# A change to a kernel

A Trainium2 kernel in raw Bass. Each change is traced through the code before it is run; then its result is given, and at the end why.

## The inputs

The reference program's inputs, by name, type and shape:

~~~text
x: float32 [128, 64, 128]
ctx_1024: float32 [128, 64, 128]
L0_xattn_Wq: float32 [128, 128]
L0_xattn_bq: float32 [128]
L0_xattn_Wk: float32 [128, 128]
L0_xattn_bk: float32 [128]
L0_xattn_Wv: float32 [128, 128]
L0_xattn_bv: float32 [128]
L0_xattn_Wo: float32 [128, 128]
L0_xattn_bo: float32 [128]
L0_ffn_weight: float32 [128, 128]
L0_ffn_bias: float32 [128]
L0_ffn_so_conv_w: float32 [32, 4]
L0_ffn_so_conv_b: float32 [32]
L0_ffn_so_gamma: float32 [32]
L0_ffn_so_beta: float32 [32]
L0_ffn_so_lin_w: float32 [128, 32]
L0_ffn_so_lin_b: float32 [128]
L0_ffn_si_conv_w: float32 [32, 4]
L0_ffn_si_conv_b: float32 [32]
L0_ffn_si_gamma: float32 [32]
L0_ffn_si_beta: float32 [32]
L0_ffn_si_lin_w: float32 [128, 32]
L0_ffn_si_lin_b: float32 [128]
~~~

## The kernel

This version passes the check below. Parts that the changes do not touch are left out, as marked.

~~~python
from contextlib import ExitStack
import numpy as np
import concourse.bass as bass
from concourse import mybir
F32 = mybir.dt.float32
BF16 = mybir.dt.bfloat16
ALU = mybir.AluOpType
ACT = mybir.ActivationFunctionType
AX = mybir.AxisListType
BATCH, SEQ, DIM, HEADS = 128, 64, 128, 16
DH = DIM // HEADS
PAIRS = 4
GROUPS = BATCH // (2 * PAIRS)
TILES = GROUPS * PAIRS
GTOK = PAIRS * 2 * SEQ
HALF = PAIRS * SEQ
PARTS = 3
RUNS = (3, 2, 1)
ROWS = sum(RUNS) * DH
KROWS = ROWS + 2
VW = DH + 1
GATES = DIM // 4
TOPK = 32
LN_EPS = 1e-5
BN_EPS = 1e-5
SCALE = float(1.0 / np.sqrt(DH).astype(np.float32))
PICKED = -3.0e38
PT_RING = 4
STACKS = 3
CTX_RING = 4
STACK = 16 * 2 * len(RUNS)
MAXES = 16 * 2
WRITES = 16 * 2
RESTS = 10
def spread(a, n):
    start = a * 64 + {3: 0, 2: 1, 1: 1 + 2 * 2 * DH}[n]
    return slice(start, start + 2 * (n * DH - 1) + 1, 2)
def wait(eng, sem, value):
    if value > 0:
        eng.wait_ge(sem, value)
def build(nc, x, ctxT, wq, wk, wv, wo, bqk, bv, bo, bf, ffn_w, conv, gate_cols, lin_w, ident, minus_rows, ones_row, out):
    with ExitStack() as ctx:
        def sb(name, shape, dt=F32):
            return ctx.enter_context(nc.sbuf_tensor(name, shape, dt))
        def ps(name, shape, dt=F32):
            return ctx.enter_context(nc.psum_tensor(name, shape, dt))
        def sem(name):
            return ctx.enter_context(nc.semaphore(name))
        xr = sb("xr", [128, TILES, DIM])
        x2n = [sb(f"x2n{s}", [128, PAIRS, DIM]) for s in range(2)]
        gates = sb("gates", [2 * GATES + 1, TILES * 128])
        stacks = [sb(f"stacks{s}", [128, 2, HEADS, HALF], BF16) for s in range(STACKS)]
        qst = [stacks[s][:, 0, :, :] for s in range(STACKS)]
        kst = [stacks[s][:, 1, :, :] for s in range(STACKS)]
# ... lines 55 to 57 left out
        q32 = sb("q32", [128, GTOK])
        k32 = sb("k32", [128, GTOK])
        q_rest = sb("q_rest", [128, GTOK])
        k_rest = sb("k_rest", [128, GTOK])
        q_parts = sb("q_parts", [128, PARTS, GTOK], BF16)
        k_parts = sb("k_parts", [128, PARTS, GTOK], BF16)
# ... lines 64 to 71 left out
        mT = sb("mT", [64, 2, 128], BF16)
        st1 = sb("st1", [128, PAIRS, 6])
        st2 = sb("st2", [128, PAIRS, 6])
        ag1 = sb("ag1", [128, PAIRS, 2])
        ag2 = sb("ag2", [128, PAIRS, 2])
        ve1 = sb("ve1", [128, PAIRS])
        ve2 = sb("ve2", [128, PAIRS])
        rs1 = sb("rs1", [128, PAIRS])
        rs2 = sb("rs2", [128, TILES])
        nm1 = sb("nm1", [128, PAIRS])
        nm2 = sb("nm2", [128, TILES])
        gate_st = sb("gate_st", [2 * GATES, GROUPS, 6])
# ... lines 84 to 106 left out
            gated_x.append(room[:, 2048:2560].rearrange("p (t c) -> p t c", t=PAIRS))
            full_s.append(room[:, 2560:3072].rearrange("p (t c) -> p t c", t=PAIRS))
            y_sb.append(room[:, 3072:3584].rearrange("p (t c) -> p t c", t=PAIRS))
        scratch = [nc.dram_tensor(f"scratch{s}", (2, 8, 128, HALF), BF16).ap() for s in range(2)]
        xsT = q32
        yin = k32[:, :].rearrange("q (p c) -> q p c", p=PAIRS)
        top_first = [sb(f"top_first{s}", [128, 2 * PAIRS, 8]) for s in range(2)]
# ... lines 114 to 123 left out
        ps_logits = [[b[:, :, :].rearrange("q h t -> q (h t)").rearrange("q (t c) -> q t c", t=2) for b in banks] for banks in (ps_row, ps_col)]
        pv_flat = ps_pv[:, 0:HEADS * 2 * VW]
        pv_view = pv_flat.rearrange("q (h a v) -> q h a v", a=2, v=VW)
        id_in, qk_in, rest_in, rows_in = sem("id_in"), sem("qk_in"), sem("rest_in"), sem("rows_in")
        x_in = [sem(f"x_in{s}") for s in range(4)]
        ctx_in = [sem(f"ctx_in{s}") for s in range(CTX_RING)]
        moved = [sem(f"moved{s}") for s in range(STACKS)]
        q_out = [sem(f"q_out{s}") for s in range(2)]
        k_out = [sem(f"k_out{s}") for s in range(2)]
        m_moved = [[sem(f"m_moved{h}{s}") for s in range(STACKS)] for h in range(2)]
        pe_xT, pe_q, pe_k, pe_v = sem("pe_xT"), sem("pe_q"), sem("pe_k"), sem("pe_v")
        pe_row, pe_col, pe_pv = sem("pe_row"), sem("pe_col"), sem("pe_pv")
# ... lines 136 to 139 left out
        act_ln2, act_x2T, act_conv, act_gelu = (sem(f"act_{n}") for n in ("ln2", "x2T", "conv", "gelu"))
        dve_st1, dve_ag1, dve_st2, dve_ag2 = (sem(f"dve_{n}") for n in ("st1", "ag1", "st2", "ag2"))
        dve_max, dve_mhi, dve_m = sem("dve_max"), sem("dve_mhi"), sem("dve_m")
        dve_den, dve_attn, dve_x1, dve_gate = (sem(f"dve_{n}") for n in ("den", "attn", "x1", "gate"))
        dve_split, dve_bias = sem("dve_split"), sem("dve_bias")
        gp_qsplit = sem("gp_qsplit")
        dve_half, dve_idb, dve_frame = sem("dve_half"), sem("dve_idb"), sem("dve_frame")
        dve_ksplit, dve_ab = sem("dve_ksplit"), sem("dve_ab")
        dve_ve1, dve_nm1, dve_ve2, dve_nm2 = (sem(f"dve_{n}") for n in ("ve1", "nm1", "ve2", "nm2"))
        gp_rs1, gp_rs2, gp_split, gp_xb, gp_bn = (sem(f"gp_{n}") for n in ("rs1", "rs2", "split", "xb", "bn"))
        p2_x2T, p2_lin, p2_full, p2_xsT, p2_yin = (sem(f"p2_{n}") for n in ("x2T", "lin", "full", "xsT", "yin"))
# ... lines 151 to 156 left out
        FIRST, LAST = -3, GROUPS + 2
        def there(g):
            return 0 <= g < GROUPS
        def tile(tensor, g):
            return tensor[:, PAIRS * g:PAIRS * (g + 1), :]
        def upto(n):
            return min(n, GROUPS)
        def slot(g):
            return g % STACKS
        def uses(g):
            return g // STACKS + 1
        block = ctx.enter_context(nc.Block())
        @block.sync
        def _(sp):
            def load_x(g):
                if g >= 4:
                    wait(sp, dve_ag1, g - 3)
                sp.dma_start(tile(xr, g), tile(x, g)).then_inc(x_in[g % 4], 16)
            def load_ctx(g):
                wait(sp, pe_v, g - CTX_RING + 1)
                sp.dma_start(cT[g % CTX_RING][:, :, :, :], ctxT[:, g]).then_inc(ctx_in[g % CTX_RING], 16)
            load_x(0)
            load_ctx(0)
            sp.dma_start(idf[:, :], ident).then_inc(id_in, 16)
            for g in (1, 2):
                load_x(g)
                load_ctx(g)
            for dst, src in ((wv_sb, wv), (wo_sb, wo), (bv_wide, bv), (bo_row, bo), (conv_sb, conv), (gcol, gate_cols),
                             (wf_sb, ffn_w), (lin_sb, lin_w), (bf_row, bf)):
                sp.dma_start(dst[:, :], src).then_inc(rest_in, 16)
            sp.dma_start(gates[2 * GATES:2 * GATES + 1, :], ones_row).then_inc(rest_in, 16)
            for a in range(2):
                for s in range(STACKS):
                    sp.dma_start(kst[s][a * 64 + ROWS:a * 64 + KROWS, :, :].rearrange("r h t -> r (h t)"), minus_rows).then_inc(rows_in, 16)
            def write_parts(g, parts, first, done):
                s = g % 2
                if parts is k_parts:
                    wait(sp, dve_ksplit, 4)
                    wait(sp, gp_split, 4 * g)
                else:
                    wait(sp, dve_split, 4 * min(g + 1, 2))
                    wait(sp, gp_qsplit, 4 * (g - 1))
                if g >= 2:
                    wait(sp, moved[slot(g - 2)], STACK * uses(g - 2))
                for a in range(2):
                    sp.dma_start(scratch[s][a, first:first + PARTS].rearrange("n c t -> c n t"),
                                 parts[:, :, a * HALF:(a + 1) * HALF]).then_inc(done[s], 16)
            def stack(g):
                s, d = g % 2, slot(g)
                wait(sp, k_out[s], WRITES * (g // 2 + 1))
                wait(sp, q_out[s], WRITES * (g // 2 + 1))
                wait(sp, pe_col, 8 * (g - STACKS + 1))
                for n in RUNS:
                    for a in range(2):
                        if n == 1:
                            src = scratch[s][a, 0:2 * PARTS:2 * PARTS - 1]
                            src = src.rearrange("k (i h) t -> i k (h t)", h=HEADS)
                        else:
                            step = 2 * PARTS - n
                            src = scratch[s][a, 0:2 * step].rearrange("(k n) (i h) t -> k n i h t", k=2, h=HEADS)[:, 0:n]
                            src = src.rearrange("k n i h t -> (n i) k (h t)")
                        sp.dma_start(stacks[d][spread(a, n), :, :, :].rearrange("r k h t -> r k (h t)"), src).then_inc(moved[d], 16)
            def maxima(g, hp):
                wait(sp, act_mT, 2 * g + hp + 1)
                wait(sp, pe_col, 8 * (g - STACKS + 1))
                for a in range(2):
                    rows = slice(a * 64 + ROWS, a * 64 + KROWS)
                    sp.dma_start(qst[slot(g)][rows, :, hp * 128:(hp + 1) * 128],
                                 mT[a * 2 * HEADS:(a + 1) * 2 * HEADS, hp, :]).then_inc(m_moved[hp][slot(g)], 16)
            for t in range(FIRST, LAST + 1):
                if 3 <= t + 3 < GROUPS:
                    load_ctx(t + 3)
# ... lines 229 to 239 left out
            for g in range(GROUPS):
                if g < GROUPS - 1:
                    wait(sp, g2_sum, 4 * g + 4)
                else:
                    sp.wait_ge(d2_out, 4)
                sp.dma_start(tile(out, g), y_sb[g % 2][:, :, :]).then_inc(out_done[g % 2], 16)
            for s in range(2):
                sp.wait_ge(out_done[s], 16 * GROUPS // 2)
        @block.tensor
        def _(pe):
            def key_side(g, hp, j):
                s = slot(g)
                if j == 0:
                    wait(pe, m_moved[hp][s], MAXES * uses(g))
                if g < STACKS and hp == 0 and j == 0:
                    pe.wait_ge(rows_in, 16 * 2 * STACKS)
                wait(pe, act_exp, 8 * g + 4 * hp + 2 * j)
                for hh in range(HEADS // 2):
                    h = j * (HEADS // 2) + hh
                    for pp, a in ((0, 0), (1, 1), (1, 0), (0, 1)):
                        rows = slice(a * 64, a * 64 + KROWS)
                        cols = slice((2 * hp + pp) * SEQ, (2 * hp + pp + 1) * SEQ)
                        mm = pe.matmul(ps_col[a][pp * SEQ:(pp + 1) * SEQ, hh, :], kst[s][rows, h, cols], qst[s][rows, h, cols],
                                       start=True, stop=True)
                        if hh == HEADS // 2 - 1 and pp != a:
                            mm.then_inc(pe_col, 1)
            def values(g, hp, j):
                s = g % 2
# ... lines 268 to 278 left out
            def turn_attn(g, hp):
                wait(pe, dve_attn, 2 * g + hp + 1)
                wait(pe, dve_x1, 2 * g + hp)
                for a in range(2):
                    mm = pe.transpose(ps_mix[:, a * 128:(a + 1) * 128], attn[:, hp, a, :], idf[:, :])
                mm.then_inc(pe_attnT, 1)
            def out_proj(g, hp):
                wait(pe, act_attnT, 2 * g + hp + 1)
                for pp in range(2):
                    mm = pe.matmul(ps_mix[:, pp * DIM:(pp + 1) * DIM], attnT[:, hp, pp, :], wo_sb[:, :],
                                   start=True, stop=True)
                mm.then_inc(pe_out, 1)
            def query_side(g, hp, j):
                s = slot(g)
                if hp == 0 and j == 0:
                    wait(pe, moved[s], STACK * uses(g))
                wait(pe, dve_max, 8 * g + 4 * hp + 2 * j)
                for hh in range(HEADS // 2):
                    h = j * (HEADS // 2) + hh
                    for pp, a in ((0, 0), (1, 1), (1, 0), (0, 1)):
                        rows = slice(a * 64, a * 64 + ROWS)
                        cols = slice((2 * hp + pp) * SEQ, (2 * hp + pp + 1) * SEQ)
                        mm = pe.matmul(ps_row[a][pp * SEQ:(pp + 1) * SEQ, hh, :], qst[s][rows, h, cols], kst[s][rows, h, cols],
                                       start=True, stop=True)
                        if hh == HEADS // 2 - 1 and pp != a:
                            mm.then_inc(pe_row, 1)
            def turn_max(g, hp):
                wait(pe, dve_m, 2 * g + hp + 1)
                if hp == 0:
                    wait(pe, act_x2T, g - 2)
                else:
                    wait(pe, act_xT, upto(g + 4))
                pe.transpose(ps_turn[0:64, 0:64].bitcast(BF16), m_parts[:, hp, :, :, :].rearrange("q a x h -> q (a x h)"),
                             idb[:, :]).then_inc(pe_mT, 1)
            def keys(g):
                wait(pe, ctx_in[g % CTX_RING], 16 * (g // CTX_RING + 1))
                wait(pe, act_q, g)
                wait(pe, act_v, g - 2)
                wait(pe, act_conv, g - 5)
                pe.matmul(ps_proj[:, :], wk_sb[:, :], cT[g % CTX_RING][:, :, :, :].rearrange("c a p m -> c (a p m)"),
                          start=True, stop=True).then_inc(pe_k, 1)
            def queries(g):
                wait(pe, act_xT, g + 1)
                wait(pe, act_k, g + 1)
                pe.matmul(ps_proj[:, :], wq_sb[:, :], xnT[:, :, :, :].rearrange("c a p s -> c (a p s)"),
                          start=True, stop=True).then_inc(pe_q, 1)
            def values_in(g):
                wait(pe, act_q, upto(g + 3))
                for x in range(PAIRS):
                    a, hp = x // 2, x % 2
                    mm = pe.matmul(ps_proj[:, x * DIM:(x + 1) * DIM],
                                   cT[g % CTX_RING][:, a, 2 * hp:2 * hp + 2, :].rearrange("c p m -> c (p m)"), wv_sb[:, :],
                                   start=True, stop=True)
                mm.then_inc(pe_v, 1)
            def turn_x2(g):
                wait(pe, act_ln2, g + 1)
                wait(pe, act_mT, min(2 * g + 6, 2 * GROUPS))
                for p in range(PAIRS):
                    mm = pe.transpose(ps_turn[:, p * 128:(p + 1) * 128], x2n[g % 2][:, p, :], idf[:, :])
                mm.then_inc(pe_x2T, 1)
            def convolve(g):
                wait(pe, act_x2T, g + 1)
                wait(pe, act_v, upto(g + 4))
                wait(pe, act_conv, g)
                pe.matmul(ps_proj[0:2 * GATES, :], conv_sb[:, :], x2T[:, :], start=True, stop=True).then_inc(pe_conv, 1)
            def turn_x(g):
                wait(pe, act_ln1, g + 1)
                wait(pe, act_xT, g)
                wait(pe, act_mT, 2 * (g - 3) + 1)
                for p in range(PAIRS):
                    mm = pe.transpose(ps_turn[:, p * 128:(p + 1) * 128], xn[g % 2][:, p, :], idf[:, :])
                mm.then_inc(pe_xT, 1)
# ... lines 351 to 469 left out
        def _(act):
            def exp_half(g, b):
                wait(act, pe_col, 8 * g + b + 1)
                wait(act, pe_pv, 4 * g + (b - PT_RING) // 2 + 1)
                act.activation(pT[:, b % PT_RING, :, :], ps_col[b % 2][:, :, :], ACT.Exp, scale=SCALE).then_inc(act_exp, 1)
            def norm(g, dst, rs, nm, first):
                for p in range(PAIRS):
                    n = first + p
                    ins = act.activation(dst[:, p, :], xr[:, PAIRS * g + p, :], ACT.Identity, bias=nm[:, n:n + 1], scale=rs[:, n:n + 1])
                return ins
            def keys_out(g):
                wait(act, pe_k, g + 1)
                wait(act, dve_ksplit, 4 * min(g, 1))
                wait(act, gp_split, 4 * (g - 1))
                act.activation(k32[:, :], ps_proj[:, :], ACT.Identity, bias=bqk_sb[:, 1:2]).then_inc(act_k, 1)
            def queries_out(g):
                wait(act, pe_q, g + 1)
                wait(act, dve_split, 4 * min(g, 2))
                wait(act, gp_qsplit, 4 * (g - 2))
                act.activation(q32[:, :], ps_proj[:, :], ACT.Identity, bias=bqk_sb[:, 0:1]).then_inc(act_q, 1)
            def values_out(g):
                s = g % 2
                wait(act, pe_v, g + 1)
                wait(act, pe_pv, 4 * (g - 1))
                if g == 0:
                    act.wait_ge(dve_frame, 4)
                for half in range(2):
                    rows = slice(half * SEQ, (half + 1) * SEQ)
                    ins = act.activation(vx[s][rows, :, :, half * VW:half * VW + DH],
                                         ps_proj[rows, :].rearrange("k (p h i) -> k p h i", p=PAIRS, i=DH), ACT.Copy)
                ins.then_inc(act_v, 1)
            def max_out(g, hp):
                wait(act, pe_mT, 2 * g + hp + 1)
                if g >= 1:
                    wait(act, m_moved[hp][slot(g - 1)], MAXES * uses(g - 1))
                act.activation(mT[:, hp, :], ps_turn[0:64, 0:64].bitcast(BF16), ACT.Copy).then_inc(act_mT, 1)
            def attn_out(g, hp):
                wait(act, pe_attnT, 2 * g + hp + 1)
                act.activation(attnT[:, hp, :, :].rearrange("d p m -> d (p m)"), ps_mix[:, 0:256], ACT.Copy).then_inc(act_attnT, 1)
            for dst, src in ((wk_sb, wk), (bqk_sb, bqk), (wq_sb, wq)):
                act.dma_start(dst[:, :], src).then_inc(qk_in, 16)
            act.wait_ge(dve_half, 2)
            act.activation(nothing[:, 1:2], nothing[:, 0:1], ACT.Identity)
            act.wait_ge(qk_in, 48)
            keys_out(0)
            for t in range(FIRST, LAST + 1):
# ... lines 516 to 567 left out
            def again(g):
                wait(act, pe_x2T, GROUPS)
                wait(act, p2_x2T, g - 1)
                wait(act, g2_xs, g - 1)
                norm(g, x2n[g % 2], rs2, nm2, PAIRS * g).then_inc(a2_x2, 1)
# ... lines 573 to 584 left out
                    def left(p, gate):
                        part = picked[s][:, p, gate * DIM:(gate + 1) * DIM]
                        n = 2 * p + gate
                        return act.activation(part, part, ACT.Exp, bias=neg_max[s][:, n:n + 1])
# ... lines 589 to 647 left out
        def _(dve):
            def stats(g, st, ag, st_sem, ag_sem, used, used_count):
                wait(dve, ag_sem, g)
                for p in range(PAIRS):
                    ins = dve.bn_stats(st[:, p, :], xr[:, PAIRS * g + p, :])
                ins.then_inc(st_sem, 1)
                wait(dve, used, used_count)
                wait(dve, st_sem, g + 1)
                for p in range(PAIRS):
                    ins = dve.bn_aggr(ag[:, p, :], st[:, p, :])
                ins.then_inc(ag_sem, 1)
            def row_max(g, b):
                wait(dve, pe_row, 8 * g + b + 1)
                hp, j, a = b // 4, (b // 2) % 2, b % 2
                if b % 4 == 0:
                    wait(dve, dve_m, 2 * (g - 1) + hp + 1)
                dve.tensor_reduce(m32[:, hp, a, j * (HEADS // 2):(j + 1) * (HEADS // 2)], ps_row[a][:, :, :],
                                  AX.X, ALU.max).then_inc(dve_max, 1)
            def max_parts(g, hp):
                wait(dve, dve_max, 8 * g + 4 * hp + 4)
                wait(dve, pe_mT, 2 * (g - 1) + hp + 1)
                dve.tensor_copy(m_parts[:, hp, :, 0, :], m32[:, hp, :, :]).then_inc(dve_mhi, 1)
                wait(dve, dve_mhi, 2 * g + hp + 1)
                dve.tensor_tensor(m_parts[:, hp, :, 1, :], m32[:, hp, :, :], m_parts[:, hp, :, 0, :],
                                  ALU.subtract).then_inc(dve_m, 1)
            def normalise(g, hp):
                wait(dve, pe_pv, 4 * g + 2 * hp + 2)
                wait(dve, dve_attn, 2 * (g - 1) + hp + 1)
                dve.reciprocal(den[:, hp, :, :], pv_view[:, :, :, DH]).then_inc(dve_den, 1)
                wait(dve, pe_attnT, 2 * (g - 1) + hp + 1)
                wait(dve, dve_den, 2 * g + hp + 1)
                for a in range(2):
                    ins = dve.tensor_tensor(attn[:, hp, a, :].rearrange("q (h i) -> q h i", i=DH), pv_view[:, :, a, 0:DH],
                                            den[:, hp, :, a].unsqueeze(2).broadcast_to([128, HEADS, DH]), ALU.mult)
                ins.then_inc(dve_attn, 1)
            def residual(g, hp):
                wait(dve, pe_out, 2 * g + hp + 1)
                wait(dve, gp_xb, g + 1)
                part = xr[:, PAIRS * g + 2 * hp:PAIRS * g + 2 * hp + 2, :]
                dve.tensor_tensor(part, part, ps_mix[:, 0:2 * DIM].rearrange("q (p c) -> q p c", p=2), ALU.add).then_inc(dve_x1, 1)
            def split_queries(g):
                wait(dve, act_q, g + 1)
                if g >= 1:
                    wait(dve, q_out[(g - 1) % 2], WRITES * ((g - 1) // 2 + 1))
                wait(dve, dve_split, 4 * g)
                dve.tensor_copy(q_parts[:, 0, :], q32[:, :]).then_inc(dve_split, 1)
                wait(dve, dve_split, 4 * g + 1)
                dve.tensor_tensor(q_rest[:, :], q32[:, :], q_parts[:, 0, :], ALU.subtract).then_inc(dve_split, 1)
                wait(dve, dve_split, 4 * g + 2)
                dve.tensor_copy(q_parts[:, 1, :], q_rest[:, :]).then_inc(dve_split, 1)
                wait(dve, dve_split, 4 * g + 3)
                dve.tensor_tensor(q_parts[:, 2, :], q_rest[:, :], q_parts[:, 1, :], ALU.subtract).then_inc(dve_split, 1)
            def split_first_keys():
                dve.wait_ge(act_k, 1)
                dve.tensor_copy(k_parts[:, 2, :], k32[:, :]).then_inc(dve_ksplit, 1)
                dve.wait_ge(dve_ksplit, 1)
                dve.tensor_tensor(k_rest[:, :], k32[:, :], k_parts[:, 2, :], ALU.subtract).then_inc(dve_ksplit, 1)
                dve.wait_ge(dve_ksplit, 2)
                dve.tensor_copy(k_parts[:, 1, :], k_rest[:, :]).then_inc(dve_ksplit, 1)
                dve.wait_ge(dve_ksplit, 3)
                dve.tensor_tensor(k_parts[:, 0, :], k_rest[:, :], k_parts[:, 1, :], ALU.subtract).then_inc(dve_ksplit, 1)
            def urgent_rstd(g, ag, ve, rs, nm, ready, added, powered, done):
                wait(dve, ready, g + 1)
                dve.tensor_scalar(ve[:, :], ag[:, :, 1], LN_EPS, None, ALU.add).then_inc(added, 1)
                wait(dve, powered, 4 * g + 4)
                dve.scalar_tensor_tensor(nm, ag[:, :, 0], -1.0, rs, ALU.mult, ALU.mult).then_inc(done, 1)
            def first_stats(g):
                if there(g):
                    wait(dve, x_in[g % 4], 16 * (g // 4 + 1))
                    stats(g, st1, ag1, dve_st1, dve_ag1, gp_rs1, 4 * g)
            dve.memset(half_neg[:, :], -0.5).then_inc(dve_half, 1)
            dve.memset(nothing[:, :], 0.0).then_inc(dve_half, 1)
            for t in range(FIRST - 1, LAST + 2):
                if there(t - 1):
                    row_max(t - 1, 6)
                    row_max(t - 1, 7)
                    max_parts(t - 1, 1)
                if t == 0:
                    dve.tensor_copy(idb[:, :], idf[:, :]).then_inc(dve_idb, 1)
                    dve.wait_ge(pe_bias, 1)
                    dve.wait_ge(rest_in, 16 * RESTS)
                    dve.tensor_tensor(bo_row[:, :], bo_row[:, :], ps_mix[:, 0:DIM], ALU.add).then_inc(dve_bias, 1)
                if there(t - 2):
                    residual(t - 2, 0)
                if there(t - 4):
                    g = t - 4
                    wait(dve, act_conv, g + 1)
                    dve.bn_stats(gate_st[:, g, :], gates[0:2 * GATES, g * GTOK:(g + 1) * GTOK]).then_inc(dve_gate, 1)
                if there(t - 2):
                    normalise(t - 2, 1)
                if there(t):
                    row_max(t, 0)
                    row_max(t, 1)
                if t == FIRST + 1:
                    split_first_keys()
                if t < 0:
                    if there(t + 2) and t >= FIRST:
                        split_queries(t + 2)
                else:
                    first_stats(t + 4)
                if t == FIRST + 1:
                    for s in range(2):
                        dve.memset(vx[s][:, :, :, :].rearrange("k p h v -> k (p h v)"), 0.0).then_inc(dve_frame, 1)
                    dve.wait_ge(dve_frame, 2)
                    for s in range(2):
                        for a in range(2):
                            ins = dve.memset(vx[s][a * SEQ:(a + 1) * SEQ, :, :, a * VW + DH], 1.0)
                        ins.then_inc(dve_frame, 1)
                if there(t):
                    row_max(t, 2)
                    row_max(t, 3)
                    max_parts(t, 0)
                if there(t - 2):
                    residual(t - 2, 1)
                    wait(dve, dve_x1, 2 * (t - 2) + 2)
                    stats(t - 2, st2, ag2, dve_st2, dve_ag2, gp_rs2, 4 * (t - 2))
                    if t - 2 == GROUPS - 1:
                        last = slice(TILES - PAIRS, TILES)
                        urgent_rstd(GROUPS - 1, ag2, ve2, rs2[:, last], nm2[:, last], dve_ag2, dve_ve2, gp_rs2, dve_nm2)
                if there(t - 1):
                    normalise(t - 1, 0)
                if there(t):
                    row_max(t, 4)
                    row_max(t, 5)
                if t < 0:
                    first_stats(t + 4)
                    if t + 4 == 0:
                        urgent_rstd(0, ag1, ve1, rs1[:, :], nm1[:, :], dve_ag1, dve_ve1, gp_rs1, dve_nm1)
                        dve.wait_ge(dve_nm1, 1)
            dve.wait_ge(dve_gate, GROUPS)
            dve.bn_aggr(gate_ag[:, :], gate_st[:, :, :].rearrange("c g n -> c (g n)")).then_inc(dve_gate, 1)
            dve.wait_ge(dve_gate, GROUPS + 1)
            dve.tensor_scalar(gate_ab[:, 0:1], gate_ag[:, 1:2], BN_EPS, None, ALU.add).then_inc(dve_ab, 1)
            dve.wait_ge(gp_bn, 1)
# ... lines 782 to 784 left out
            dve.wait_ge(dve_ab, 3)
            dve.tensor_tensor(gate_ab[:, 3:4], gcol[:, 2:3], gate_ab[:, 0:1], ALU.subtract).then_inc(dve_ab, 1)
            def chain(n):
                return n // 2, slice((n % 2) * DIM, (n % 2 + 1) * DIM)
# ... lines 789 to 840 left out
        def _(pool):
# ... lines 842 to 857 left out
            def add_bias(g):
                if g == 0:
                    pool.wait_ge(dve_bias, 1)
                wait(pool, act_ln1, g + 1)
                pool.tensor_tensor(tile(xr, g), tile(xr, g), bo_row[:, :].unsqueeze(1).broadcast_to([128, PAIRS, DIM]),
                                   ALU.add).then_inc(gp_xb, 1)
            def split_keys(g):
                wait(pool, act_k, g + 1)
                if g >= 1:
                    wait(pool, k_out[(g - 1) % 2], WRITES * ((g - 1) // 2 + 1))
                wait(pool, gp_split, 4 * (g - 1))
                pool.tensor_copy(k_parts[:, 2, :], k32[:, :]).then_inc(gp_split, 1)
                wait(pool, gp_split, 4 * (g - 1) + 1)
                pool.tensor_tensor(k_rest[:, :], k32[:, :], k_parts[:, 2, :], ALU.subtract).then_inc(gp_split, 1)
                wait(pool, gp_split, 4 * (g - 1) + 2)
                pool.tensor_copy(k_parts[:, 1, :], k_rest[:, :]).then_inc(gp_split, 1)
                wait(pool, gp_split, 4 * (g - 1) + 3)
                pool.tensor_tensor(k_parts[:, 0, :], k_rest[:, :], k_parts[:, 1, :], ALU.subtract).then_inc(gp_split, 1)
            def split_queries(g):
                wait(pool, act_q, g + 1)
                wait(pool, q_out[(g - 1) % 2], WRITES * ((g - 1) // 2 + 1))
                wait(pool, gp_qsplit, 4 * (g - 2))
                pool.tensor_copy(q_parts[:, 0, :], q32[:, :]).then_inc(gp_qsplit, 1)
                wait(pool, gp_qsplit, 4 * (g - 2) + 1)
                pool.tensor_tensor(q_rest[:, :], q32[:, :], q_parts[:, 0, :], ALU.subtract).then_inc(gp_qsplit, 1)
                wait(pool, gp_qsplit, 4 * (g - 2) + 2)
                pool.tensor_copy(q_parts[:, 1, :], q_rest[:, :]).then_inc(gp_qsplit, 1)
                wait(pool, gp_qsplit, 4 * (g - 2) + 3)
                pool.tensor_tensor(q_parts[:, 2, :], q_rest[:, :], q_parts[:, 1, :], ALU.subtract).then_inc(gp_qsplit, 1)
            pool.wait_ge(dve_half, 1)
            for t in range(FIRST, LAST + 1):
                if there(t + 3):
# ... lines 890 to 901 left out
            pool.wait_ge(dve_ab, 1)
            pool.tensor_tensor(gate_ab[:, 1:2], gate_ab[:, 0:1], half_neg[0:2 * GATES, 0:1], ALU.pow).then_inc(gp_bn, 1)
            for t in range(0, GROUPS + 1):
                if there(t):
# ... lines 906 to 934 left out
                    wait(pool, a2_yin, g + 1)
                    pool.tensor_tensor(y_sb[s][:, :, :], y_sb[s][:, :, :], yin[:, :, :], ALU.add).then_inc(g2_sum, 1)
_INPUTS = ("x", "ctxT", "wq", "wk", "wv", "wo", "bqk", "bv", "bo", "bf", "ffn_w", "conv", "gate_cols", "lin_w",
           "ident", "minus_rows", "ones_row")
def layouts(inp):
    f = np.float32
    p = {n.replace("L0_", ""): np.asarray(v) for n, v in inp.items()}
    def by_group(a):
        return a.reshape(GROUPS, 2, PAIRS, SEQ, DIM)
    order = np.arange(DIM).reshape(HEADS, DH).T.reshape(-1)
    conv = np.zeros((DIM, 2 * GATES), f)
    lin = np.zeros((2 * GATES + 1, 2 * DIM), f)
    for n, side in enumerate(("so", "si")):
        for g in range(GATES):
            conv[4 * g:4 * g + 4, n * GATES + g] = p[f"ffn_{side}_conv_w"][g]
        lin[n * GATES:(n + 1) * GATES, n * DIM:(n + 1) * DIM] = p[f"ffn_{side}_lin_w"].T
        lin[2 * GATES, n * DIM:(n + 1) * DIM] = p[f"ffn_{side}_lin_b"]
    return {
        "x": by_group(p["x"]).transpose(1, 3, 0, 2, 4).reshape(128, TILES, DIM),
        "ctxT": by_group(p["ctx_1024"]).transpose(4, 0, 1, 2, 3),
        "wq": p["xattn_Wq"].T[:, order], "wk": p["xattn_Wk"].T[:, order],
        "wv": p["xattn_Wv"].T, "wo": p["xattn_Wo"].T,
        "bqk": np.stack([p["xattn_bq"][order], p["xattn_bk"][order]], 1),
        "bv": np.repeat(p["xattn_bv"][:, None], 128, 1),
        "bo": np.repeat(p["xattn_bo"][None], 128, 0), "bf": np.repeat(p["ffn_bias"][None], 128, 0),
        "ffn_w": p["ffn_weight"], "conv": conv,
        "gate_cols": np.stack([np.concatenate([p[f"ffn_so_{n}"], p[f"ffn_si_{n}"]]) for n in ("conv_b", "gamma", "beta")], 1),
        "lin_w": lin, "ident": np.eye(128, dtype=f),
        "minus_rows": np.full((2, HEADS * HALF), -1.0, mybir.dt.np(BF16)), "ones_row": np.ones((1, TILES * 128), f),
    }
def kernel(**inputs):
    import concourse.bacc as bacc
    from concourse.bass_utils import run_bass_kernel_spmd
    nc = bacc.Bacc("TRN2", target_bir_lowering=False, num_devices=1)
    arrays, args = {}, []
    for name, a in layouts(inputs).items():
        a = np.ascontiguousarray(a)
        arrays[f"in_{name}_dram"] = a
        args.append(nc.dram_tensor(f"in_{name}_dram", a.shape, mybir.dt.from_np(a.dtype), kind="ExternalInput").ap())
    args.append(nc.dram_tensor("out_dram", (128, TILES, DIM), F32, kind="ExternalOutput").ap())
    build(nc, *args)
    got = run_bass_kernel_spmd(nc, [arrays], core_ids=[0]).results[0]["out_dram"]
    return got.reshape(2, SEQ, GROUPS, PAIRS, DIM).transpose(2, 0, 3, 1, 4).reshape(BATCH, SEQ, DIM)
~~~

## The check

Each version is built for the chip and then run in the instruction-level simulator with its race detector on. The run must end, and the outputs must be finite and agree with the reference within bounds. A version can fail by a data race, a semaphore race, a deadlock, NaN or inf, wrong values, a read of memory that it has not written, or a refusal by the build. The simulator fills memory that was never written with NaN and refuses most reads of bytes that still belong to an earlier tile.

## Change 1, to the kernel above

~~~diff
--- before.py
+++ after.py
@@ -15,9 +15,9 @@
 GTOK = PAIRS * 2 * SEQ
 HALF = PAIRS * SEQ
 PARTS = 3
-RUNS = (3, 2, 1)
-ROWS = sum(RUNS) * DH
-KROWS = ROWS + 2
+MID, HIGH, LOW = 0, 1, 2
+RUNS = ((MID, MID), (HIGH, MID), (MID, HIGH))
+MAX_ROWS = slice(3, 128, 32)
 VW = DH + 1
 GATES = DIM // 4
 TOPK = 32
@@ -28,17 +28,13 @@
 PT_RING = 4
 STACKS = 3
 CTX_RING = 4
-STACK = 16 * 2 * len(RUNS)
-MAXES = 16 * 2
+STACK = 16 * (2 * len(RUNS) + 1)
 WRITES = 16 * 2
 RESTS = 10
-def spread(a, n):
-    start = a * 64 + {3: 0, 2: 1, 1: 1 + 2 * 2 * DH}[n]
-    return slice(start, start + 2 * (n * DH - 1) + 1, 2)
 def wait(eng, sem, value):
     if value > 0:
         eng.wait_ge(sem, value)
-def build(nc, x, ctxT, wq, wk, wv, wo, bqk, bv, bo, bf, ffn_w, conv, gate_cols, lin_w, ident, minus_rows, ones_row, out):
+def build(nc, x, ctxT, wq, wk, wv, wo, bqk, bv, bo, bf, ffn_w, conv, gate_cols, lin_w, ident, fixed_rows, ones_row, out):
     with ExitStack() as ctx:
         def sb(name, shape, dt=F32):
             return ctx.enter_context(nc.sbuf_tensor(name, shape, dt))
@@ -107,7 +103,7 @@
             gated_x.append(room[:, 2048:2560].rearrange("p (t c) -> p t c", t=PAIRS))
             full_s.append(room[:, 2560:3072].rearrange("p (t c) -> p t c", t=PAIRS))
             y_sb.append(room[:, 3072:3584].rearrange("p (t c) -> p t c", t=PAIRS))
-        scratch = [nc.dram_tensor(f"scratch{s}", (2, 8, 128, HALF), BF16).ap() for s in range(2)]
+        scratch = [nc.dram_tensor(f"scratch{s}", (2, 2 * PARTS, 128, HALF), BF16).ap() for s in range(2)]
         xsT = q32
         yin = k32[:, :].rearrange("q (p c) -> q p c", p=PAIRS)
         top_first = [sb(f"top_first{s}", [128, 2 * PAIRS, 8]) for s in range(2)]
@@ -144,6 +140,7 @@
         dve_split, dve_bias = sem("dve_split"), sem("dve_bias")
         gp_qsplit = sem("gp_qsplit")
         dve_half, dve_idb, dve_frame = sem("dve_half"), sem("dve_idb"), sem("dve_frame")
+        dve_zero, gp_zero = sem("dve_zero"), sem("gp_zero")
         dve_ksplit, dve_ab = sem("dve_ksplit"), sem("dve_ab")
         dve_ve1, dve_nm1, dve_ve2, dve_nm2 = (sem(f"dve_{n}") for n in ("ve1", "nm1", "ve2", "nm2"))
         gp_rs1, gp_rs2, gp_split, gp_xb, gp_bn = (sem(f"gp_{n}") for n in ("rs1", "rs2", "split", "xb", "bn"))
@@ -185,9 +182,6 @@
                              (wf_sb, ffn_w), (lin_sb, lin_w), (bf_row, bf)):
                 sp.dma_start(dst[:, :], src).then_inc(rest_in, 16)
             sp.dma_start(gates[2 * GATES:2 * GATES + 1, :], ones_row).then_inc(rest_in, 16)
-            for a in range(2):
-                for s in range(STACKS):
-                    sp.dma_start(kst[s][a * 64 + ROWS:a * 64 + KROWS, :, :].rearrange("r h t -> r (h t)"), minus_rows).then_inc(rows_in, 16)
             def write_parts(g, parts, first, done):
                 s = g % 2
                 if parts is k_parts:
@@ -201,28 +195,27 @@
                 for a in range(2):
                     sp.dma_start(scratch[s][a, first:first + PARTS].rearrange("n c t -> c n t"),
                                  parts[:, :, a * HALF:(a + 1) * HALF]).then_inc(done[s], 16)
+            def two_parts(g, first):
+                return scratch[g % 2][:, first:first + 2].rearrange("a n (i h) t -> a (n i) (h t)", h=HEADS)
             def stack(g):
                 s, d = g % 2, slot(g)
+                if g < STACKS:
+                    wait(sp, gp_zero if g == 1 else dve_zero, 1 + g // 2)
+                    sp.dma_start(kst[d][MAX_ROWS, :, :].rearrange("r h t -> r (h t)"), fixed_rows[0:4]).then_inc(rows_in, 16)
                 wait(sp, k_out[s], WRITES * (g // 2 + 1))
                 wait(sp, q_out[s], WRITES * (g // 2 + 1))
                 wait(sp, pe_col, 8 * (g - STACKS + 1))
-                for n in RUNS:
-                    for a in range(2):
-                        if n == 1:
-                            src = scratch[s][a, 0:2 * PARTS:2 * PARTS - 1]
-                            src = src.rearrange("k (i h) t -> i k (h t)", h=HEADS)
-                        else:
-                            step = 2 * PARTS - n
-                            src = scratch[s][a, 0:2 * step].rearrange("(k n) (i h) t -> k n i h t", k=2, h=HEADS)[:, 0:n]
-                            src = src.rearrange("k n i h t -> (n i) k (h t)")
-                        sp.dma_start(stacks[d][spread(a, n), :, :, :].rearrange("r k h t -> r k (h t)"), src).then_inc(moved[d], 16)
+                sp.dma_start(qst[d][MAX_ROWS, :, :].rearrange("r h t -> r (h t)"), fixed_rows[4:8]).then_inc(moved[d], 16)
+                for run, (q_first, k_first) in enumerate(RUNS):
+                    rows = slice(run, 128, 4)
+                    sp.dma_start(kst[d][rows, :, :].rearrange("r h t -> r (h t)"),
+                                 two_parts(g, PARTS + k_first)).then_inc(moved[d], 16)
+                    sp.dma_start(qst[d][rows, :, :].rearrange("r h t -> r (h t)"),
+                                 two_parts(g, q_first)).then_inc(moved[d], 16)
             def maxima(g, hp):
                 wait(sp, act_mT, 2 * g + hp + 1)
-                wait(sp, pe_col, 8 * (g - STACKS + 1))
-                for a in range(2):
-                    rows = slice(a * 64 + ROWS, a * 64 + KROWS)
-                    sp.dma_start(qst[slot(g)][rows, :, hp * 128:(hp + 1) * 128],
-                                 mT[a * 2 * HEADS:(a + 1) * 2 * HEADS, hp, :]).then_inc(m_moved[hp][slot(g)], 16)
+                wait(sp, moved[slot(g)], STACK * uses(g))
+                sp.dma_start(qst[slot(g)][MAX_ROWS, :, hp * 128:(hp + 1) * 128], mT[:, hp, :]).then_inc(m_moved[hp][slot(g)], 16)
             for t in range(FIRST, LAST + 1):
                 if 3 <= t + 3 < GROUPS:
                     load_ctx(t + 3)
@@ -250,14 +243,12 @@
             def key_side(g, hp, j):
                 s = slot(g)
                 if j == 0:
-                    wait(pe, m_moved[hp][s], MAXES * uses(g))
-                if g < STACKS and hp == 0 and j == 0:
-                    pe.wait_ge(rows_in, 16 * 2 * STACKS)
+                    wait(pe, m_moved[hp][s], 16 * uses(g))
                 wait(pe, act_exp, 8 * g + 4 * hp + 2 * j)
                 for hh in range(HEADS // 2):
                     h = j * (HEADS // 2) + hh
                     for pp, a in ((0, 0), (1, 1), (1, 0), (0, 1)):
-                        rows = slice(a * 64, a * 64 + KROWS)
+                        rows = slice(a * 64, a * 64 + 64)
                         cols = slice((2 * hp + pp) * SEQ, (2 * hp + pp + 1) * SEQ)
                         mm = pe.matmul(ps_col[a][pp * SEQ:(pp + 1) * SEQ, hh, :], kst[s][rows, h, cols], qst[s][rows, h, cols],
                                        start=True, stop=True)
@@ -292,11 +283,13 @@
                 s = slot(g)
                 if hp == 0 and j == 0:
                     wait(pe, moved[s], STACK * uses(g))
+                    if g < STACKS:
+                        pe.wait_ge(rows_in, 16 * (g + 1))
                 wait(pe, dve_max, 8 * g + 4 * hp + 2 * j)
                 for hh in range(HEADS // 2):
                     h = j * (HEADS // 2) + hh
                     for pp, a in ((0, 0), (1, 1), (1, 0), (0, 1)):
-                        rows = slice(a * 64, a * 64 + ROWS)
+                        rows = slice(a * 64, a * 64 + 64)
                         cols = slice((2 * hp + pp) * SEQ, (2 * hp + pp + 1) * SEQ)
                         mm = pe.matmul(ps_row[a][pp * SEQ:(pp + 1) * SEQ, hh, :], qst[s][rows, h, cols], kst[s][rows, h, cols],
                                        start=True, stop=True)
@@ -501,7 +494,7 @@
             def max_out(g, hp):
                 wait(act, pe_mT, 2 * g + hp + 1)
                 if g >= 1:
-                    wait(act, m_moved[hp][slot(g - 1)], MAXES * uses(g - 1))
+                    wait(act, m_moved[hp][slot(g - 1)], 16 * uses(g - 1))
                 act.activation(mT[:, hp, :], ps_turn[0:64, 0:64].bitcast(BF16), ACT.Copy).then_inc(act_mT, 1)
             def attn_out(g, hp):
                 wait(act, pe_attnT, 2 * g + hp + 1)
@@ -690,22 +683,22 @@
                 if g >= 1:
                     wait(dve, q_out[(g - 1) % 2], WRITES * ((g - 1) // 2 + 1))
                 wait(dve, dve_split, 4 * g)
-                dve.tensor_copy(q_parts[:, 0, :], q32[:, :]).then_inc(dve_split, 1)
+                dve.tensor_copy(q_parts[:, HIGH, :], q32[:, :]).then_inc(dve_split, 1)
                 wait(dve, dve_split, 4 * g + 1)
-                dve.tensor_tensor(q_rest[:, :], q32[:, :], q_parts[:, 0, :], ALU.subtract).then_inc(dve_split, 1)
+                dve.tensor_tensor(q_rest[:, :], q32[:, :], q_parts[:, HIGH, :], ALU.subtract).then_inc(dve_split, 1)
                 wait(dve, dve_split, 4 * g + 2)
-                dve.tensor_copy(q_parts[:, 1, :], q_rest[:, :]).then_inc(dve_split, 1)
+                dve.tensor_copy(q_parts[:, MID, :], q_rest[:, :]).then_inc(dve_split, 1)
                 wait(dve, dve_split, 4 * g + 3)
-                dve.tensor_tensor(q_parts[:, 2, :], q_rest[:, :], q_parts[:, 1, :], ALU.subtract).then_inc(dve_split, 1)
+                dve.tensor_tensor(q_parts[:, LOW, :], q_rest[:, :], q_parts[:, MID, :], ALU.subtract).then_inc(dve_split, 1)
             def split_first_keys():
                 dve.wait_ge(act_k, 1)
-                dve.tensor_copy(k_parts[:, 2, :], k32[:, :]).then_inc(dve_ksplit, 1)
+                dve.tensor_copy(k_parts[:, HIGH, :], k32[:, :]).then_inc(dve_ksplit, 1)
                 dve.wait_ge(dve_ksplit, 1)
-                dve.tensor_tensor(k_rest[:, :], k32[:, :], k_parts[:, 2, :], ALU.subtract).then_inc(dve_ksplit, 1)
+                dve.tensor_tensor(k_rest[:, :], k32[:, :], k_parts[:, HIGH, :], ALU.subtract).then_inc(dve_ksplit, 1)
                 dve.wait_ge(dve_ksplit, 2)
-                dve.tensor_copy(k_parts[:, 1, :], k_rest[:, :]).then_inc(dve_ksplit, 1)
+                dve.tensor_copy(k_parts[:, MID, :], k_rest[:, :]).then_inc(dve_ksplit, 1)
                 dve.wait_ge(dve_ksplit, 3)
-                dve.tensor_tensor(k_parts[:, 0, :], k_rest[:, :], k_parts[:, 1, :], ALU.subtract).then_inc(dve_ksplit, 1)
+                dve.tensor_tensor(k_parts[:, LOW, :], k_rest[:, :], k_parts[:, MID, :], ALU.subtract).then_inc(dve_ksplit, 1)
             def urgent_rstd(g, ag, ve, rs, nm, ready, added, powered, done):
                 wait(dve, ready, g + 1)
                 dve.tensor_scalar(ve[:, :], ag[:, :, 1], LN_EPS, None, ALU.add).then_inc(added, 1)
@@ -717,6 +710,7 @@
                     stats(g, st1, ag1, dve_st1, dve_ag1, gp_rs1, 4 * g)
             dve.memset(half_neg[:, :], -0.5).then_inc(dve_half, 1)
             dve.memset(nothing[:, :], 0.0).then_inc(dve_half, 1)
+            dve.memset(stacks[0][:, :, :, :].bitcast(F32).rearrange("r k h t -> r (k h t)"), 0.0).then_inc(dve_zero, 1)
             for t in range(FIRST - 1, LAST + 2):
                 if there(t - 1):
                     row_max(t - 1, 6)
@@ -727,24 +721,16 @@
                     dve.wait_ge(pe_bias, 1)
                     dve.wait_ge(rest_in, 16 * RESTS)
                     dve.tensor_tensor(bo_row[:, :], bo_row[:, :], ps_mix[:, 0:DIM], ALU.add).then_inc(dve_bias, 1)
-                if there(t - 2):
-                    residual(t - 2, 0)
-                if there(t - 4):
-                    g = t - 4
-                    wait(dve, act_conv, g + 1)
-                    dve.bn_stats(gate_st[:, g, :], gates[0:2 * GATES, g * GTOK:(g + 1) * GTOK]).then_inc(dve_gate, 1)
-                if there(t - 2):
-                    normalise(t - 2, 1)
                 if there(t):
                     row_max(t, 0)
                     row_max(t, 1)
+                if there(t - 2):
+                    residual(t - 2, 0)
+                    normalise(t - 2, 1)
                 if t == FIRST + 1:
                     split_first_keys()
-                if t < 0:
-                    if there(t + 2) and t >= FIRST:
-                        split_queries(t + 2)
-                else:
-                    first_stats(t + 4)
+                if FIRST <= t < 0 and there(t + 2):
+                    split_queries(t + 2)
                 if t == FIRST + 1:
                     for s in range(2):
                         dve.memset(vx[s][:, :, :, :].rearrange("k p h v -> k (p h v)"), 0.0).then_inc(dve_frame, 1)
@@ -753,10 +739,22 @@
                         for a in range(2):
                             ins = dve.memset(vx[s][a * SEQ:(a + 1) * SEQ, :, :, a * VW + DH], 1.0)
                         ins.then_inc(dve_frame, 1)
+                    dve.memset(stacks[2][:, :, :, :].bitcast(F32).rearrange("r k h t -> r (k h t)"), 0.0).then_inc(dve_zero, 1)
                 if there(t):
                     row_max(t, 2)
                     row_max(t, 3)
                     max_parts(t, 0)
+                if there(t - 4):
+                    g = t - 4
+                    wait(dve, act_conv, g + 1)
+                    dve.bn_stats(gate_st[:, g, :], gates[0:2 * GATES, g * GTOK:(g + 1) * GTOK]).then_inc(dve_gate, 1)
+                first_stats(t + 4)
+                if t + 4 == 0:
+                    urgent_rstd(0, ag1, ve1, rs1[:, :], nm1[:, :], dve_ag1, dve_ve1, gp_rs1, dve_nm1)
+                    dve.wait_ge(dve_nm1, 1)
+                if there(t):
+                    row_max(t, 4)
+                    row_max(t, 5)
                 if there(t - 2):
                     residual(t - 2, 1)
                     wait(dve, dve_x1, 2 * (t - 2) + 2)
@@ -766,14 +764,6 @@
                         urgent_rstd(GROUPS - 1, ag2, ve2, rs2[:, last], nm2[:, last], dve_ag2, dve_ve2, gp_rs2, dve_nm2)
                 if there(t - 1):
                     normalise(t - 1, 0)
-                if there(t):
-                    row_max(t, 4)
-                    row_max(t, 5)
-                if t < 0:
-                    first_stats(t + 4)
-                    if t + 4 == 0:
-                        urgent_rstd(0, ag1, ve1, rs1[:, :], nm1[:, :], dve_ag1, dve_ve1, gp_rs1, dve_nm1)
-                        dve.wait_ge(dve_nm1, 1)
             dve.wait_ge(dve_gate, GROUPS)
             dve.bn_aggr(gate_ag[:, :], gate_st[:, :, :].rearrange("c g n -> c (g n)")).then_inc(dve_gate, 1)
             dve.wait_ge(dve_gate, GROUPS + 1)
@@ -866,24 +856,25 @@
                 if g >= 1:
                     wait(pool, k_out[(g - 1) % 2], WRITES * ((g - 1) // 2 + 1))
                 wait(pool, gp_split, 4 * (g - 1))
-                pool.tensor_copy(k_parts[:, 2, :], k32[:, :]).then_inc(gp_split, 1)
+                pool.tensor_copy(k_parts[:, HIGH, :], k32[:, :]).then_inc(gp_split, 1)
                 wait(pool, gp_split, 4 * (g - 1) + 1)
-                pool.tensor_tensor(k_rest[:, :], k32[:, :], k_parts[:, 2, :], ALU.subtract).then_inc(gp_split, 1)
+                pool.tensor_tensor(k_rest[:, :], k32[:, :], k_parts[:, HIGH, :], ALU.subtract).then_inc(gp_split, 1)
                 wait(pool, gp_split, 4 * (g - 1) + 2)
-                pool.tensor_copy(k_parts[:, 1, :], k_rest[:, :]).then_inc(gp_split, 1)
+                pool.tensor_copy(k_parts[:, MID, :], k_rest[:, :]).then_inc(gp_split, 1)
                 wait(pool, gp_split, 4 * (g - 1) + 3)
-                pool.tensor_tensor(k_parts[:, 0, :], k_rest[:, :], k_parts[:, 1, :], ALU.subtract).then_inc(gp_split, 1)
+                pool.tensor_tensor(k_parts[:, LOW, :], k_rest[:, :], k_parts[:, MID, :], ALU.subtract).then_inc(gp_split, 1)
             def split_queries(g):
                 wait(pool, act_q, g + 1)
                 wait(pool, q_out[(g - 1) % 2], WRITES * ((g - 1) // 2 + 1))
                 wait(pool, gp_qsplit, 4 * (g - 2))
-                pool.tensor_copy(q_parts[:, 0, :], q32[:, :]).then_inc(gp_qsplit, 1)
+                pool.tensor_copy(q_parts[:, HIGH, :], q32[:, :]).then_inc(gp_qsplit, 1)
                 wait(pool, gp_qsplit, 4 * (g - 2) + 1)
-                pool.tensor_tensor(q_rest[:, :], q32[:, :], q_parts[:, 0, :], ALU.subtract).then_inc(gp_qsplit, 1)
+                pool.tensor_tensor(q_rest[:, :], q32[:, :], q_parts[:, HIGH, :], ALU.subtract).then_inc(gp_qsplit, 1)
                 wait(pool, gp_qsplit, 4 * (g - 2) + 2)
-                pool.tensor_copy(q_parts[:, 1, :], q_rest[:, :]).then_inc(gp_qsplit, 1)
+                pool.tensor_copy(q_parts[:, MID, :], q_rest[:, :]).then_inc(gp_qsplit, 1)
                 wait(pool, gp_qsplit, 4 * (g - 2) + 3)
-                pool.tensor_tensor(q_parts[:, 2, :], q_rest[:, :], q_parts[:, 1, :], ALU.subtract).then_inc(gp_qsplit, 1)
+                pool.tensor_tensor(q_parts[:, LOW, :], q_rest[:, :], q_parts[:, MID, :], ALU.subtract).then_inc(gp_qsplit, 1)
+            pool.memset(stacks[1][:, :, :, :].bitcast(F32).rearrange("r k h t -> r (k h t)"), 0.0).then_inc(gp_zero, 1)
             pool.wait_ge(dve_half, 1)
             for t in range(FIRST, LAST + 1):
                 if there(t + 3):
@@ -935,7 +926,7 @@
                     wait(pool, a2_yin, g + 1)
                     pool.tensor_tensor(y_sb[s][:, :, :], y_sb[s][:, :, :], yin[:, :, :], ALU.add).then_inc(g2_sum, 1)
 _INPUTS = ("x", "ctxT", "wq", "wk", "wv", "wo", "bqk", "bv", "bo", "bf", "ffn_w", "conv", "gate_cols", "lin_w",
-           "ident", "minus_rows", "ones_row")
+           "ident", "fixed_rows", "ones_row")
 def layouts(inp):
     f = np.float32
     p = {n.replace("L0_", ""): np.asarray(v) for n, v in inp.items()}
@@ -960,7 +951,7 @@
         "ffn_w": p["ffn_weight"], "conv": conv,
         "gate_cols": np.stack([np.concatenate([p[f"ffn_so_{n}"], p[f"ffn_si_{n}"]]) for n in ("conv_b", "gamma", "beta")], 1),
         "lin_w": lin, "ident": np.eye(128, dtype=f),
-        "minus_rows": np.full((2, HEADS * HALF), -1.0, mybir.dt.np(BF16)), "ones_row": np.ones((1, TILES * 128), f),
+        "fixed_rows": np.repeat(np.array([-1.0, 0.0], mybir.dt.np(BF16)), 4 * HEADS * HALF).reshape(8, -1), "ones_row": np.ones((1, TILES * 128), f),
     }
 def kernel(**inputs):
     import concourse.bacc as bacc
~~~

### Trace

**Step 1. Hunks in order.**
- Constants: parts become `MID, HIGH, LOW = 0, 1, 2`. `RUNS` holds three pairs, `MAX_ROWS = slice(3, 128, 32)`, and `STACK = 16 * 7 = 112`. `spread` and `MAXES` go.
- `scratch` shrinks from 8 to 6 parts. `dve_zero` and `gp_zero` are new.
- SP: the six early `minus_rows` DMAs go. `stack` writes `kst` fixed rows (`rows_in`), `qst` fixed rows and six runs (`moved`). `maxima` is one DMA.
- PE: contractions cover 64 rows. The `rows_in` wait moves from `key_side` to `query_side`, with value `16 * (g + 1)`.
- ACT: the `max_out` multiplier is 16.
- DVE and Pool: part indices are renamed and renumbered. Three memsets zero `stacks`. The DVE loop is reordered.
- Host: `fixed_rows` replaces `minus_rows`.

**Step 2. Do the runs give the same six products?** Scratch parts 0..2 are q mid, high, low; parts 3..5 are k mid, high, low. Run `(MID, MID)` pairs mid·mid and high·high. Run `(HIGH, MID)` pairs high·mid and low·high. Run `(MID, HIGH)` pairs mid·high and high·low. These are the old six products. Every split writes HIGH first, then the rest, then MID, then LOW. The set of products is kept.

**Step 3. Row addresses.** `slice(run, 128, 4)` has 32 rows. `two_parts` has shape [2, 16, 4096], with n stride 8 * 4096 and i stride 4096, so `(n i)` merges. The destination is [32, 4096], the same element count. Index a = 1 begins at destination row 64 + run. The shapes differ, but the passing `maxima` already paired [2, 16, 128] with [32, 128]. Dim 0 of the SBUF side alone steps partitions, as the Trainium skill's DMA page requires.

**Step 4. Maximum rows.** Rows 3, 35, 67 and 99 receive `mT` rows 0..15, 16..31, 32..47 and 48..63. Their order is `(a x h)`, so 3 and 35 are the two parts for a = 0, and 67 and 99 those for a = 1. `fixed_rows` is 4 rows of -1 and 4 rows of 0, each 4096 long. During `query_side` the q maximum rows hold 0, so 0 times -1 adds nothing. During `key_side` they hold the maxima. The values agree.

**Step 5. Who writes the unused rows?** Rows 7, 11 and the rest of residue 3 come from the memsets. Slot 0 uses `dve_zero` 1, slot 1 uses `gp_zero` 1, and slot 2 uses `dve_zero` 2. The expression `1 + g // 2` gives 1, 1, 2. SP passes that wait before all DMAs into the slot, and PE waits `moved` at 112. The fp32 view has 128 words in its last dimension and 4096 per partition. DVE and Pool may both write SBUF. No NaN remains in rows 0..63 or 64..127.

**Step 6. Reuse of a slot.** For g = 3, SP waits `pe_col` at 8, so all `key_side(0)` matmuls are complete. They had waited for `m_moved`, which orders the new zeros after the old maxima. `maxima(3, hp)` waits `moved[0]` at 224, so zeros precede maxima. For g = 15, uses is 6 and the target is 672. `maxima(g, 0)` writes columns 0..127 while `query_side(g, 1)` reads 128..255, so they are disjoint. The -1 rows stay from the first use.

**Step 7. Scratch reuse.** `write_parts(g)` waits all 112 of `moved[slot(g - 2)]`, which includes every DMA that read that scratch slot. `write_parts(2)` targets slot 0 only after `stack(0)` has landed.

**Step 8. PE geometry.** The contraction grows from 48 or 50 rows to 64, starting at 0 or 64. Outputs still go to separate tensors by a, so the two row tiles keep different banks.

**Step 9. DVE reorder.** `row_max(t, 0)` and `row_max(t, 1)` now precede `residual(t - 2, 0)` and `normalise(t - 2, 1)`. `row_max(t, 4)` and `row_max(t, 5)` precede `residual(t - 2, 1)`. Could PE hold `query_side(t, 0, 0)` behind `turn_attn(t - 2, 1)`, which waits `dve_x1`? The PE loop is left out, so no cycle can be shown. At start, t = -4 still runs `first_stats(0)` and `urgent_rstd`. At t = -2 `split_first_keys` waits `act_k`, which does not need later DVE work. The moved gate `bn_stats` keeps its `act_conv` wait.

**Step 10. Which increments can meet the `rows_in` waits?** The old code waited once for the full total, 96. The new code has three DMAs of 16 on one semaphore, with PE waits at 16, 32 and 48. `stack(0)` issues the first, then `stack(1)` issues the second after `wait(sp, gp_zero, 1)`, before even its `k_out` wait. Nothing in `stack` waits for `rows_in`. The `moved[0]` DMAs come after the first fixed-row DMA, but the Trainium skill's DMA page states that completion is not FIFO per issuing engine and that two in-flight DMAs sharing a semaphore can satisfy the first wait with the second's increments. So `moved[0]` at 112 does not prove that the first `kst` rows landed.

**Step 11. Does another chain separate them?** `k_out[1]` and `q_out[1]` depend on projections and splits of group 1, not on `query_side(0)`. `maxima(0, 0)` waits `act_mT`, which follows PE's wait at 16, and would separate them if SP ran it before `stack(1)`. The SP loop body is left out. The printed `write_parts(2)` waits only for `moved[0]`. Other DMA streams here carry one semaphore per slot (`x_in`, `ctx_in`, `moved`, `m_moved`), whereas `rows_in` carries all three slots. If `stack(1)` is prefetched ahead of `maxima(0, 0)`, the wait at 16 can be met by mixed increments; the same question stands at 32 against `stack(2)`.

**Step 12. Weighing.** Layout, values, initialisation and slot reuse close on printed lines. The DVE reorder leaves a possible cycle that cannot be formed. The most concrete weakness is `pe.wait_ge(rows_in, 16 * (g + 1))` over DMAs that no printed line orders. The forecast is a semaphore race on `rows_in`, with real doubt because the SP order that could close it is unseen.

Verdict before the run: it fails with a semaphore race (chance of passing: 45 in 100).

### Result

The version failed with a semaphore race.

~~~text
SemaphoreRace: SP (I-100) increments semaphore 103:rows_in from 16 to 32 and is not ordered after PE (I-603)'s wait for it >= 16, which can be met by SP (I-79) (incremented it to 16) and also by this update: on hardware the wait may pass after either.
~~~

## Trying a fix

Step 10 found this: PE (I-603) is the wait at 16, SP (I-79) the DMA of `stack(0)`, and SP (I-100) that of `stack(1)`, raising `rows_in` from 16 to 32. Each slot gets its own semaphore.

~~~diff
--- before.py
+++ after.py
@@ -121,5 +121,6 @@
         pv_flat = ps_pv[:, 0:HEADS * 2 * VW]
         pv_view = pv_flat.rearrange("q (h a v) -> q h a v", a=2, v=VW)
-        id_in, qk_in, rest_in, rows_in = sem("id_in"), sem("qk_in"), sem("rest_in"), sem("rows_in")
+        id_in, qk_in, rest_in = sem("id_in"), sem("qk_in"), sem("rest_in")
+        rows_in = [sem(f"rows_in{s}") for s in range(STACKS)]
         x_in = [sem(f"x_in{s}") for s in range(4)]
         ctx_in = [sem(f"ctx_in{s}") for s in range(CTX_RING)]
@@ -202,5 +203,5 @@
                 if g < STACKS:
                     wait(sp, gp_zero if g == 1 else dve_zero, 1 + g // 2)
-                    sp.dma_start(kst[d][MAX_ROWS, :, :].rearrange("r h t -> r (h t)"), fixed_rows[0:4]).then_inc(rows_in, 16)
+                    sp.dma_start(kst[d][MAX_ROWS, :, :].rearrange("r h t -> r (h t)"), fixed_rows[0:4]).then_inc(rows_in[d], 16)
                 wait(sp, k_out[s], WRITES * (g // 2 + 1))
                 wait(sp, q_out[s], WRITES * (g // 2 + 1))
@@ -285,5 +286,5 @@
                     wait(pe, moved[s], STACK * uses(g))
                     if g < STACKS:
-                        pe.wait_ge(rows_in, 16 * (g + 1))
+                        pe.wait_ge(rows_in[s], 16)
                 wait(pe, dve_max, 8 * g + 4 * hp + 2 * j)
                 for hh in range(HEADS // 2):
~~~

Each `rows_in` semaphore now gets exactly one DMA, so its wait at 16 counts every increment there will ever be. `slot(g)` equals g for the first three groups, so writer and waiter use the same index. Two more semaphores are needed; index 103 in the message leaves room below 256 if the left-out declarations are few. The reordered DVE loop could still hide a deadlock against the unseen PE order, which is the main doubt. Chance of passing: 80 in 100.

The patched version passed the check.

The run confirms that the `rows_in` race is gone and that the DVE order, which the forecast doubted, ends without a deadlock; the patched version was not run on a chip. The patch cures the fault: it adds two semaphores and no further wait. The wait at 32 was never reported, so its part of the mend was not tested alone. No printed line shows another place to mend.

## Why change 1 failed

The rule is the message's: an increment that a wait does not count, but that can also meet it, must be ordered after the wait, or after the increments that it counts. The Trainium skill's DMA page agrees: four rows allow at most k = 4 unless the pattern is split, so each DMA may post 12 at once, and 24 passes 16 with no row landed. Before the change, every wait was for the full 96, which left nothing uncounted.

Whether a chip would be harmed is open (not run). PE also waits for `moved[0]` at 112, which counts the later `qst` fixed-row DMA, of the same shape as the `kst` one. By that page both run on the same engines, and an engine's increment lands only after its earlier writes, so this wait may cover the first rows after all. Were they late all the same, `query_side` would survive, multiplying zeros in q by memset zeros, but `key_side` has no `rows_in` wait and could miss the -1 rows.

The trace in hindsight. The forecast of the trace was right. Step 10 decided it: three increments of 16, waits at 16, 32 and 48, and no FIFO completion. Its last sentence, about `moved[0]` at 112, is too strong for a chip, since the `qst` and `kst` fixed-row DMAs have one shape. Step 11 is false in "The printed `write_parts(2)` waits only for `moved[0]`": it also waits `dve_ksplit` at 4 and `gp_split` at 8 for keys, and `dve_split` at 8 and `gp_qsplit` at 4 for queries. Whether `act_q`, behind `gp_qsplit`, leads back to PE's wait depends on the PE loop, which is left out; the finding stands, because the message shows that nothing ordered the second increment after that wait.

That also settles the SP order that step 11 left open, for the wait at 16; the message does not speak of the wait at 32.

When a single wait for the full total of several DMAs is split into waits for partial counts on the same semaphore, check that each later increment comes after the earlier wait, or after the increments which that wait counts; a second semaphore reached by later DMAs does not by itself prove that the first one landed, unless they run on the same queue and the same engines, and here it did not order the increments on `rows_in`.
